# A change to a kernel

A Trainium2 kernel in Tile. Each change is traced through the code before it is run; then its result is given, and at the end why.

## The inputs

The reference program's inputs, by name, type and shape:

~~~text
L0_attn_x: float32 [8, 512, 128]
L0_attn_W_q: float32 [128, 128]
L0_attn_b_q: float32 [128]
L0_attn_W_k: float32 [128, 128]
L0_attn_b_k: float32 [128]
L0_attn_W_v: float32 [128, 128]
L0_attn_b_v: float32 [128]
L0_attn_W_o: float32 [128, 128]
L0_attn_b_o: float32 [128]
L0_attn_rel_k_table: float32 [5, 8]
L0_attn_rel_v_table: float32 [5, 8]
L0_ffn_Wqkv: float32 [6, 128, 3072]
L0_ffn_q_scale: float32 [6, 64]
L0_ffn_k_scale: float32 [6, 64]
L0_ffn_Wo: float32 [6, 1024, 128]
L0_ffn_ln_g: float32 [6, 128]
L0_ffn_ln_b: float32 [6, 128]
L0_ffn_W1: float32 [6, 128, 682]
L0_ffn_b1: float32 [6, 682]
L0_ffn_W2: float32 [6, 341, 128]
L0_ffn_b2: float32 [6, 128]
~~~

## The kernel

This version passes the check below. Parts that the changes do not touch are left out, as marked.

~~~python
import math
from contextlib import ExitStack
import numpy as np
import concourse.bass as bass
import concourse.tile as tile
from concourse import mybir
from concourse._compat import with_exitstack
from concourse.masks import make_identity
F32 = mybir.dt.float32
F32R = mybir.dt.float32r
BF16 = mybir.dt.bfloat16
I32 = mybir.dt.int32
AF = mybir.ActivationFunctionType
ALU = mybir.AluOpType
AX = mybir.AxisListType
PSUM = bass.MemoryType.PSUM
P = 128
B, S, E = 8, 512, 128
NT = S // P
NEG = -1.0e30
AH, AD = 16, 8
INV = 1.0 / math.sqrt(AD)
DEPTH = 6
H, D = 16, 64
INNER = H * D
W = 32
AHEAD_B = 600
AHEAD_F = 0
NW = P // W
QK_SCALE = 8.0
DFF = int(E * 4 * 2 / 3)
FCH = [(c, min(P, DFF - c)) for c in range(0, DFF, P)]
LN_EPS = 1e-5
RSQRT = float(0x5F3759DF)
def rsqrt(nc, y, x, t):
    nc.vector.tensor_scalar(y.bitcast(I32), x.bitcast(I32), -0.5, RSQRT, ALU.mult, ALU.add)
    for _ in range(3):
        nc.vector.tensor_mul(t, x, y)
        nc.vector.scalar_tensor_tensor(t, t, -0.5, y, ALU.mult, ALU.mult)
        nc.vector.scalar_tensor_tensor(y, t, 1.5, y, ALU.add, ALU.mult)
@with_exitstack
def kernel_body(ctx: ExitStack, tc: tile.TileContext, i: dict, out: bass.AP):
    nc = tc.nc
    const = ctx.enter_context(tc.tile_pool(name="const", bufs=1))
    state = ctx.enter_context(tc.tile_pool(name="state", bufs=1))
    ident = const.tile([P, P], F32, name="ident")
    make_identity(nc, ident)
    ident_b = const.tile([P, P], BF16, name="ident_b")
    nc.vector.tensor_copy(ident_b, ident)
    xt = state.tile([P, B, S + 1], F32, name="xt")
    nc.vector.memset(xt[:, :, 0:1], 0.0)
    rel_attention(tc, i, ident, ident_b, xt, out)
    local_layers(tc, i, ident, ident_b, xt, out)
@with_exitstack
def rel_attention(ctx: ExitStack, tc, i, ident, ident_b, xt, out):
    nc = tc.nc
    cp = ctx.enter_context(tc.tile_pool(name="a_const", bufs=1))
    p2 = ctx.enter_context(tc.tile_pool(name="a_p2", bufs=2))
    p4 = ctx.enter_context(tc.tile_pool(name="a_p4", bufs=4))
    p8 = ctx.enter_context(tc.tile_pool(name="a_p8", bufs=8))
    ps_s = ctx.enter_context(tc.tile_pool(name="a_s", bufs=2, space=PSUM))
    ps_t = ctx.enter_context(tc.tile_pool(name="a_t", bufs=3, space=PSUM))
    ps_o = ctx.enter_context(tc.tile_pool(name="a_o", bufs=1, space=PSUM))
    masks = []
    for n in ("a_mask", "a_maskT"):
        f = p2.tile([P, P + 1], F32, name="a_mask_f")
        nc.sync.dma_start(out=f, in_=i[n])
        m = cp.tile([P, P + 1], BF16, name=n)
        nc.vector.tensor_copy(m, f)
        masks.append(m)
    mask, maskT = masks
    first = cp.tile([P, 1], F32, name="a_first")
    nc.sync.dma_start(out=first, in_=i["a_first"])
    wqkv = cp.tile([P, 3, E], F32, name="a_wqkv")
    for n, w in enumerate(("W_q", "W_k", "W_v")):
        nc.sync.dma_start(out=wqkv[:, n, :], in_=i[w])
    wo = cp.tile([P, E], F32, name="a_wo")
    nc.sync.dma_start(out=wo, in_=i["W_o"])
    bias = {}
    for name, src, rel in (
        ("q", "b_q", None),
        ("k0", "b_k", ("rel_k", 0)),
        ("k1", "b_k", ("rel_k", 1)),
        ("k2", "b_k", ("rel_k", 2)),
        ("v0", "b_v", ("rel_v", 0)),
        ("v1", "b_v", ("rel_v", 1)),
        ("v2", "b_v", ("rel_v", 2)),
        ("o", "b_o", None),
    ):
        t = cp.tile([P, E], F32, name=f"a_bias_{name}")
        nc.sync.dma_start(out=t, in_=i[src].partition_broadcast(P))
        if rel is not None:
            r = cp.tile([P, AD], F32, name=f"a_rel_{name}")
            nc.sync.dma_start(out=r, in_=i[rel[0]][rel[1]].partition_broadcast(P))
            t3 = t.rearrange("p (h d) -> p h d", d=AD)
            nc.vector.tensor_add(t3, t3, r.unsqueeze(1).to_broadcast([P, AH, AD]))
        bias[name] = t
    vpads = []
    for n in range(2):
        v = cp.tile([P, NT, AH, 32], F32, name=f"a_v{n}")
        nc.gpsimd.memset(v, 0.0)
        nc.gpsimd.memset(v[:, :, :, AD : AD + 1], 1.0)
        vpads.append(v)
    qs, ks = [], []
    for n in range(2 * NT):
        t = cp.tile([P, AH, 32], F32, name=f"a_qs{n}")
        nc.gpsimd.memset(t, 0.0)
        qs.append(t)
    for n in range(2):
        t = cp.tile([P, AH, 32], F32, name=f"a_ks{n}")
        nc.gpsimd.memset(t, 0.0)
        nc.gpsimd.memset(t[:, :, 3 * AD : 3 * AD + 2], 1.0)
        ks.append(t)
    def heads(t):
        return t.rearrange("p (h d) -> p h d", d=AD)
    def wide(t):
        return t.unsqueeze(2).to_broadcast([P, AH, AD])
    def twice(t):
        return heads(t).unsqueeze(2).to_broadcast([P, AH, 2, AD])
    def turn(src, dst, t):
        tr = ps_t.tile([P, 4, P], F32, name="a_turn_ps", tag="t")
        for g in range(4):
            nc.tensor.transpose(
                tr[:, g, :], src[:, 4 * g : 4 * g + 4, :].rearrange("p h r -> p (h r)"), ident
            )
        nc.scalar.copy(dst[:, :, t * P : (t + 1) * P], tr)
    def prepare(b):
        st = {"own": [], "v": [], "b": b}
        x = st["x"] = p2.tile([P, NT, E], F32, name="a_x")
        nc.sync.dma_start(out=x, in_=i["x"][b].rearrange("(t p) e -> p t e", p=P))
        bn = p2.tile([P, NT, 6], F32, name="a_bn")
        mv = p2.tile([P, NT, 2], F32, name="a_mv")
# ... lines 133 to 135 left out
        var = p2.tile([P, NT], F32, name="a_var")
        nc.vector.tensor_scalar_add(var, mv[:, :, 1], LN_EPS)
        rstd = p2.tile([P, NT], F32, name="a_rstd")
        rsqrt(nc, rstd, var, p2.tile([P, NT], F32, name="a_rt"))
        tr = ps_t.tile([P, S], F32, name="a_xn_ps", tag="t")
        for t in range(NT):
            xn = p2.tile([P, E], F32, name="a_xn")
            nc.vector.tensor_scalar(
                xn, x[:, t, :], mv[:, t, 0:1], rstd[:, t : t + 1], ALU.subtract, ALU.mult
            )
            nc.tensor.transpose(tr[:, t * P : (t + 1) * P], xn, ident)
        nc.scalar.copy(xt[:, b, 1 : S + 1], tr)
        nc.gpsimd.tensor_add(x, x, bias["o"].unsqueeze(1).to_broadcast([P, NT, E]))
        st["qT"] = p2.tile([P, 4, S], F32R, name="a_qT")
        st["kT"] = p2.tile([P, 4, S], F32R, name="a_kT")
        vs = vpads[b % 2]
        for t in range(NT):
            ps = ps_t.tile([P, 3, E], F32, name="a_tok_ps", tag="t")
            nc.tensor.matmul(
                ps.rearrange("p a e -> p (a e)"),
                lhsT=xt[:, b, 1 + t * P : 1 + (t + 1) * P],
                rhs=wqkv.rearrange("p a e -> p (a e)"),
                start=True,
                stop=True,
            )
            q = p2.tile([P, E], F32, name="a_q")
            k0 = p2.tile([P, E], F32, name="a_k0")
            k2 = p2.tile([P, E], F32, name="a_k2")
            v2 = p8.tile([P, E], F32, name="a_v2")
            nc.vector.tensor_add(q, ps[:, 0, :], bias["q"])
            nc.vector.tensor_add(k0, ps[:, 1, :], bias["k0"])
            nc.vector.tensor_add(k2, ps[:, 1, :], bias["k2"])
            nc.vector.tensor_add(v2, ps[:, 2, :], bias["v2"])
            nc.vector.tensor_add(vs[:, t, :, 0:AD], heads(ps[:, 2, :]), heads(bias["v0"]))
            ps1 = ps_t.tile([P, 2, E], F32, name="a_tok1_ps", tag="t")
            nc.tensor.matmul(
                ps1.rearrange("p a e -> p (a e)"),
                lhsT=xt[:, b, t * P : (t + 1) * P],
                rhs=wqkv[:, 1:3, :].rearrange("p a e -> p (a e)"),
                start=True,
                stop=True,
            )
            k1 = p2.tile([P, E], F32, name="a_k1")
            v1 = p8.tile([P, E], F32, name="a_v1")
            nc.vector.tensor_add(k1, ps1[:, 0, :], bias["k1"])
            nc.vector.tensor_add(v1, ps1[:, 1, :], bias["v1"])
            st["v"].append((v1, v2))
            qr, kr = qs[(b % 2) * NT + t], ks[t % 2]
            hi = qr[:, :, 0 : 2 * AD].rearrange("p h (a d) -> p h a d", a=2)
            nc.scalar.copy(hi.bitcast(F32R), twice(q))
            nc.vector.tensor_sub(
                qr[:, :, 2 * AD : 3 * AD].bitcast(F32R), heads(q), qr[:, :, 0:AD]
            )
            hi = kr[:, :, 0 : 4 * AD].rearrange("p h (a d) -> p h a d", a=4)[:, :, 0:3:2, :]
            nc.scalar.copy(hi.bitcast(F32R), twice(k0))
            nc.vector.tensor_sub(kr[:, :, AD : 2 * AD].bitcast(F32R), heads(k0), kr[:, :, 0:AD])
            turn(qr, st["qT"], t)
            turn(kr, st["kT"], t)
            s = p8.tile([P, 2, AH], F32, name="a_s")
            nc.gpsimd.tensor_mul(k1, k1, q)
            nc.gpsimd.tensor_mul(k2, k2, q)
            nc.vector.tensor_reduce(s[:, 0, :], heads(k1), AX.X, ALU.add)
            nc.vector.tensor_reduce(s[:, 1, :], heads(k2), AX.X, ALU.add)
            if t == 0:
                nc.vector.tensor_scalar_add(s[:, 0, :], s[:, 0, :], first)
            st["own"].append(s)
        return st
    def maxima(st):
        b = st["b"]
        st["qmT"] = p2.tile([P, 4, S], F32R, name="a_qmT")
        for t in range(NT):
            n_keys = (t + 1) * P
            k0 = max(t * P - 1, 0)
            mx = p2.tile([P, AH], F32, name="a_mx")
            for g in range(4):
                for j in range(0, 4, 2):
                    sc = ps_s.tile([P, 2, S], F32, name="a_sc_ps")
                    for a in range(2):
                        r = 32 * (j + a)
                        nc.tensor.matmul(
                            sc[:, a, :n_keys],
                            lhsT=st["qT"][r : r + 3 * AD, g, t * P : (t + 1) * P],
                            rhs=st["kT"][r : r + 3 * AD, g, :n_keys],
                            start=True,
                            stop=False,
                            skip_group_check=True,
                        )
                        nc.tensor.matmul(
                            sc[:, a, k0:n_keys],
                            lhsT=ident_b,
                            rhs=mask[:, P + 1 - (n_keys - k0) :],
                            start=False,
                            stop=True,
                            skip_group_check=True,
                        )
                    h = 4 * g + j
                    nc.vector.reduce_max(mx[:, h : h + 2], sc[:, :, :n_keys], axis=AX.X)
            s, qr = st["own"][t], qs[(b % 2) * NT + t]
            nc.vector.tensor_max(mx, mx, s[:, 0, :])
            nc.vector.tensor_max(mx, mx, s[:, 1, :])
            nm = p2.tile([P, AH], F32, name="a_nm")
            nc.vector.tensor_scalar_mul(nm, mx, -1.0)
            hi = qr[:, :, 3 * AD]
            nc.vector.tensor_copy(hi.bitcast(F32R), nm)
            nc.vector.tensor_sub(qr[:, :, 3 * AD + 1].bitcast(F32R), nm, hi)
            turn(qr, st["qmT"], t)
            nc.vector.tensor_add(s, s, nm.unsqueeze(1).to_broadcast([P, 2, AH]))
            nc.scalar.activation(s, s, AF.Exp, scale=INV)
    def values(st):
        vs = vpads[st["b"] % 2]
        st["o"] = p2.tile([P, 4, S], F32, name="a_ou")
        later = []
        for g in range(4):
            o = ps_o.tile([P, S], F32, name="a_o_ps")
            for c in range(NT):
                n = S - c * P
                prs = []
                for j in range(4):
                    r = slice(32 * j, 32 * j + 3 * AD + 2)
                    ps = ps_t.tile([P, S], F32, name="a_st_ps", tag="t")
                    nc.tensor.matmul(
                        ps[:, :n],
                        lhsT=st["kT"][r, g, c * P : (c + 1) * P],
                        rhs=st["qmT"][r, g, c * P :],
                        start=True,
                        stop=False,
                        skip_group_check=True,
                    )
                    m = min(n, P + 1)
                    nc.tensor.matmul(
                        ps[:, :m],
                        lhsT=ident_b,
                        rhs=maskT[:, :m],
                        start=False,
                        stop=True,
                        skip_group_check=True,
                    )
                    pr = p8.tile([P, S], F32, name="a_p")
                    nc.scalar.activation(pr[:, :n], ps[:, :n], AF.Exp, scale=INV)
                    prs.append(pr)
                later.append((g, c, n, prs, o))
                if len(later) > 1:
                    product(st, vs, *later.pop(0))
        for step in later:
            product(st, vs, *step)
    def product(st, vs, g, c, n, prs, o):
        for j, pr in enumerate(prs):
            nc.tensor.matmul(
                o[32 * j : 32 * j + 32, c * P :],
                lhsT=vs[:, c, 4 * g + j, :],
                rhs=pr[:, :n],
                start=(c == 0),
                stop=(c == NT - 1),
                skip_group_check=True,
            )
        if c == NT - 1:
            nc.vector.tensor_copy(st["o"][:, g, :], o)
    def join(st, t):
        s, (v1, v2) = st["own"][t], st["v"][t]
        tr = ps_t.tile([P, 4, P], F32, name="a_ou_ps", tag="t")
        for g in range(4):
            nc.tensor.transpose(tr[:, g, :], st["o"][:, g, t * P : (t + 1) * P], ident)
        got = tr.rearrange("p g (h d) -> p (g h) d", d=32)
        rs = p2.tile([P, AH], F32, name="a_rs")
        nc.vector.tensor_add(rs, s[:, 0, :], s[:, 1, :])
        nc.vector.tensor_add(rs, rs, got[:, :, AD])
        nc.vector.reciprocal(rs, rs)
        nc.gpsimd.tensor_mul(heads(v1), heads(v1), wide(s[:, 0, :]))
        nc.gpsimd.tensor_mul(heads(v2), heads(v2), wide(s[:, 1, :]))
        nc.gpsimd.tensor_add(v1, v1, v2)
        o = p2.tile([P, E], F32, name="a_o")
        nc.vector.tensor_add(heads(o), got[:, :, 0:AD], heads(v1))
        nc.vector.tensor_mul(heads(o), heads(o), wide(rs))
        tr = ps_t.tile([P, P], F32, name="a_oT_ps", tag="t")
        nc.tensor.transpose(tr, o, ident)
        oT = p2.tile([P, P], F32, name="a_oT")
        nc.scalar.copy(oT, tr)
        y = ps_t.tile([P, E], F32, name="a_y_ps", tag="t")
        nc.tensor.matmul(y, lhsT=oT, rhs=wo, start=True, stop=True)
        at = st["x"][:, t, :]
        nc.vector.tensor_add(at, at, y)
        if t == NT - 1:
            nc.sync.dma_start(
                out=out[st["b"]].rearrange("(t p) e -> p t e", p=P), in_=st["x"]
            )
    st = prepare(0)
    for b in range(B):
        maxima(st)
        after = prepare(b + 1) if b + 1 < B else None
        values(st)
        for t in range(NT):
            join(st, t)
        st = after
@with_exitstack
def local_layers(ctx: ExitStack, tc, i, ident, ident_b, xt, out):
    nc = tc.nc
    cp = ctx.enter_context(tc.tile_pool(name="b_const", bufs=1))
    wp = ctx.enter_context(tc.tile_pool(name="b_w", bufs=2))
    w1p = ctx.enter_context(tc.tile_pool(name="b_w1", bufs=1))
    p1 = ctx.enter_context(tc.tile_pool(name="b_p1", bufs=1))
    p2 = ctx.enter_context(tc.tile_pool(name="b_p2", bufs=2))
    p3 = ctx.enter_context(tc.tile_pool(name="b_p3", bufs=3))
    vp = ctx.enter_context(tc.tile_pool(name="b_vw", bufs=10))
    ps_qk = ctx.enter_context(tc.tile_pool(name="b_qk", bufs=2, space=PSUM))
    ps_sc = ctx.enter_context(tc.tile_pool(name="b_sc", bufs=2, space=PSUM))
    ps_x = ctx.enter_context(tc.tile_pool(name="b_x", bufs=4, space=PSUM))
    mask_f = p1.tile([P, 2, NW, 2 * W], F32, name="mask_f", tag="fsq")
    nc.sync.dma_start(out=mask_f, in_=i["b_mask"])
    masks = cp.tile([P, 2, NW, 2 * W], BF16, name="masks")
    nc.vector.tensor_copy(masks, mask_f)
    ones = cp.tile([P, P], F32, name="ones")
    nc.vector.memset(ones, 1.0)
    mean_w = cp.tile([P, P], F32, name="mean_w")
    nc.vector.memset(mean_w, 1.0 / E)
    last = {}
    def in_turn(step):
        ins = step.ins
        if "any" in last:
            tc.add_manual_dep(
                ins,
                last["any"].name,
                mybir.DependencyInfo(mybir.DependencyClass.NoSync, mybir.DependencyReason.DATA),
                reason="one table at a time",
            )
        last["any"] = ins
    def split(hi, lo, x, lo_engine=None):
        nc.scalar.copy(hi, x)
        (lo_engine or nc.vector).tensor_sub(lo, x, hi.bitcast(F32))
    def product(ps, lhs, rhs):
        (ah, al), (bh, bl) = lhs, rhs
        nc.tensor.matmul(ps, lhsT=ah, rhs=bh, start=True, stop=False)
        nc.tensor.matmul(ps, lhsT=ah, rhs=bl, start=False, stop=False)
        nc.tensor.matmul(ps, lhsT=al, rhs=bh, start=False, stop=True)
    def load(l):
        w = {}
        raw = wp.tile([P, 2 * DFF], F32, name="w1", bufs=1)
        nc.sync.dma_start(out=raw, in_=i["W1"][l])
        w["1"] = [wp.tile([P, 2 * DFF], F32R, name=f"w1_{k}", bufs=1) for k in ("hi", "lo")]
        split(*w["1"], raw)
        w["2"] = wp.tile([P, len(FCH), E], F32, name="w2", bufs=1)
        for n, (c, m) in enumerate(FCH):
            nc.sync.dma_start(out=w["2"][:m, n, :], in_=i["W2"][l, c : c + m, :])
        w["g"] = wp.tile([P, 3], F32, name="wg")
        for n, k in enumerate(("ln_g", "ln_b", "b2")):
            nc.sync.dma_start(out=w["g"][:, n : n + 1], in_=i[k][l].unsqueeze(1))
        w["b1"] = wp.tile([P, 2, len(FCH)], F32, name="wb1")
# ... lines 382 to 388 left out
    def load_tables(l):
        sc = wp.tile([P, 4, D], F32, name="wsc", bufs=1)
# ... lines 391 to 394 left out
        rot = wp.tile([P, 4, NT, D], F32, name="wrot")
# ... lines 396 to 401 left out
    def load_projection(l, n):
        halves = []
        for c in (2 * n, 2 * n + 1):
            raw = wp.tile([P, 512], F32, name="wqk_raw")
            nc.sync.dma_start(out=raw, in_=i["Wqk"][l, c])
            hi = w1p.tile([P, 512], F32R, name=f"wqk_hi{c}")
            lo = w1p.tile([P, 512], F32R, name=f"wqk_lo{c}")
            split(hi, lo, raw)
            halves.append((hi, lo))
        return halves
    def load_values(l):
        wv = p1.tile([P, INNER], F32, name="wv_raw")
        nc.sync.dma_start(out=wv, in_=i["Wv"][l])
        wo = p1.tile([P, H // 2, E], F32, name="wo_raw")
        nc.sync.dma_start(out=wo, in_=i["Wo"][l].rearrange("(c p) e -> p c e", p=P))
        wvT = p3.tile([P, H // 2, P], F32, name="wvT", tag="wide")
        for c in range(2):
            tr = ps_x.tile([P, 4, P], F32, name="wvT_ps", tag="x")
# ... lines 420 to 424 left out
        hi = w1p.tile([P, 4, 4, E], F32R, name="wvo_hi")
        lo = w1p.tile([P, 4, 4, E], F32R, name="wvo_lo")
# ... lines 427 to 429 left out
        for p in range(2):
            r = slice(D * p, D * p + D)
            for g in range(2):
                ps = ps_x.tile([P, 4, P], F32, name="wvo_ps", tag="x")
# ... lines 434 to 442 left out
                if (p, g) != (0, 0):
                    yield
    def shift_copy(dst, b, engine):
        engine(dst[0 : E // 2, :], xt[0 : E // 2, b, 1 : S + 1])
        engine(dst[E // 2 : E, :], xt[E // 2 : E, b, 0:S])
    def shifted(b):
        hi = p2.tile([P, S], F32R, name="xs_hi")
        lo = p2.tile([P, S], F32R, name="xs_lo")
        shift_copy(hi, b, nc.scalar.copy)
        for r, c in ((slice(0, E // 2), slice(1, S + 1)), (slice(E // 2, E), slice(0, S))):
            nc.vector.tensor_sub(lo[r, :], xt[r, b, c], hi[r, :].bitcast(F32))
        return hi, lo
    def halves(xs, t):
        return [x[:, t * P : (t + 1) * P] for x in xs]
    def project(n, part):
        l, b, t = tiles[n]
        if part == 0:
            ready[n] = {"ss": p2.tile([P, 2, H], F32, name="ss")}
        xs, w, ss = streams[l, b], projections[l, part], ready[n]["ss"]
        cos, sin = (
            tables[l][:, 2 * part + m, t, :].rearrange("p (a d) -> p a d", a=2) for m in range(2)
        )
        def wide(x):
            return x.unsqueeze(1).to_broadcast([P, H, D // 2])
        q = p2.tile([P, H, 2, D // 2], F32, name="q", bufs=4)
        v = p3.tile([P, H, 2, D // 2], F32, name="rot", tag="wide")
        sq = p2.tile([P, 2, H, D // 2], F32, name="sq")
        for a in range(2):
            ps = ps_qk.tile([P, H, D // 2], F32, name="qk_ps")
            product(ps.rearrange("p h d -> p (h d)"), halves(xs, t), w[a])
            nc.vector.tensor_mul(q[:, :, a], ps, wide(cos[:, a, :]))
            nc.vector.tensor_mul(v[:, :, 1 - a], ps, wide(sin[:, 1 - a, :]))
            with tc.high_priority(offset=AHEAD_B):
                nc.scalar.activation(sq[:, a], ps, AF.Square)
        nc.gpsimd.tensor_add(q, q, v)
        nc.vector.tensor_reduce(
            ss[:, part, :], sq.rearrange("p a h d -> p h a d"), AX.XY, ALU.add
        )
        ready[n][part] = q.rearrange("p h a d -> p h (a d)")
        if part == 0:
            return
        nc.vector.tensor_scalar_max(ss, ss, 1e-24)
        r = p2.tile([P, 2, H], F32, name="rn")
        rsqrt(nc, r, ss, p2.tile([P, 2, H], F32, name="rn_t"))
        for m in range(2):
            q = ready[n][m]
            nc.gpsimd.tensor_mul(q, q, r[:, m, :].unsqueeze(2).to_broadcast([P, H, D]))
    def key_tile():
        return p2.tile([P, H // 2, W + P], F32, name="kT", bufs=3)
    def turn_q(n):
        turned[n] = {"q": p2.tile([P, H // 2, P], F32, name="qT")}
        turn(ready[n][0], [(turned[n]["q"], slice(0, P))])
    def turn_k(n):
        t = tiles[n][2]
        kT = keyed.pop(n, None)
        if kT is None:
            kT = key_tile()
            nc.vector.memset(kT[:, :, 0:W], 0.0)
        to = [(kT[:, :, W : W + P], slice(0, P))]
        if t + 1 < NT:
            keyed[n + 1] = key_tile()
            to.append((keyed[n + 1][:, :, 0:W], slice(P - W, P)))
        turn(ready.pop(n)[1], to)
        turned[n]["k"] = kT
    def turn(q, dst):
        for c in range(2):
            tr = ps_x.tile([P, 4, P], F32, name="qkT_ps", tag="x")
            for m in range(4):
                hp = 4 * c + m
                nc.tensor.transpose(
                    tr[:, m, :], q[:, 2 * hp : 2 * hp + 2, :].rearrange("p h d -> p (h d)"), ident
                )
            with tc.high_priority(offset=AHEAD_B):
                for to, of in dst:
                    nc.scalar.copy(to[:, 4 * c : 4 * c + 4, :], tr[:, :, of])
    def scores(n, p):
        t = tiles[n][2]
        if p == 0:
            probs[n] = {
                "pr": p2.tile([P, 2, 2, NW, 2 * W], F32, name="pr"),
                "mx": p2.tile([P, 2, 2, NW], F32, name="mx"),
                "sm": p2.tile([P, 2 * 2 * NW], F32, name="sm"),
            }
        pr, mx, sm = (probs[n][k] for k in ("pr", "mx", "sm"))
        qT, kT = turned[n]["q"], turned[n]["k"]
        mask = masks[:, 0 if t == 0 else 1].rearrange("p w k -> p (w k)")
        ps = ps_sc.tile([P, 2, NW, 2 * W], F32, name="sc_ps")
# ... lines 530 to 568 left out
        pT = p2.tile([P, 2, 2, NW, 2, W], F32, name="pT")
# ... lines 570 to 573 left out
    def values(n, js):
        l, b, t = tiles[n]
        if js[0] == 0:
            valued[n] = [vp.tile([P, 2, 2, E], F32, name="vw") for _ in range(NW)]
        for j in js:
            ps = ps_x.tile([P, 512], F32, name="v_ps", tag="x")
            product(ps, halves(streams[l, b], t), joint[l][j])
            v = p3.tile([P, 512], F32, name="v")
            with tc.high_priority(offset=AHEAD_B):
                nc.scalar.copy(v, ps)
            for w in range(NW):
                nc.sync.dma_start(
                    out=valued[n][w][32 * j : 32 * j + 32].rearrange("p a g e -> p (a g e)"),
                    in_=v[W * w : W * w + W, :],
                )
    def attend(n):
        t, pT = tiles[n][2], probs.pop(n)
        y = ps_x.tile([P, E], F32, name="y_ps", tag="x")
# ... lines 592 to 605 left out
        ys = p2.tile([P, E], F32, name="ys")
# ... lines 607 to 609 left out
    def add(n):
        l, b, t = tiles[n]
        yT = ps_x.tile([P, P], F32, name="yT_ps", tag="x")
        nc.tensor.transpose(yT, attended.pop(n), ident)
        at = xt[:, b, 1 + t * P : 1 + (t + 1) * P]
        nc.vector.tensor_add(at, at, yT)
    def feed_forward(l, b, w):
        yield
        xs = p1.tile([P, S], F32, name="fx")
        shift_copy(xs, b, nc.vector.tensor_copy)
        mean = ps_x.tile([P, S], F32, name="mean_ps", tag="x")
# ... lines 621 to 624 left out
        sq = p1.tile([P, S], F32, name="fsq")
        nc.scalar.activation(sq, xs, AF.Square)
        var = ps_x.tile([P, NT], F32, name="var_ps", tag="x")
# ... lines 628 to 635 left out
        ve = p1.tile([P, NT], F32, name="ve")
        nc.vector.tensor_scalar_add(ve, var, LN_EPS)
        rstd = p1.tile([P, NT], F32, name="rstd")
        rsqrt(nc, rstd, ve, p1.tile([P, NT], F32, name="rstd_t"))
# ... lines 640 to 642 left out
        dg = p1.tile([P, NT, P], F32, name="dg", tag="fsq")
# ... lines 644 to 648 left out
        wide = ps_x.tile([P, S], F32, name="rstd_ps", tag="x")
# ... lines 650 to 656 left out
        hi = p1.tile([P, S], F32R, name="fx_hi")
        lo = p1.tile([P, S], F32R, name="fx_lo")
# ... lines 659 to 662 left out
        for n, (c, m) in enumerate(FCH):
            gate = ps_x.tile([P, S], F32, name="gate_ps", tag="x")
# ... lines 665 to 667 left out
        for n, (c, m) in enumerate(FCH):
            h = p3.tile([P, S], F32, name="h")
# ... lines 670 to 676 left out
        for n, (c, m) in enumerate(FCH):
            h = hidden[n]
            val = ps_x.tile([P, S], F32, name="val_ps", tag="x")
# ... lines 680 to 686 left out
        y = ps_x.tile([P, S], F32, name="f_ps", tag="x")
# ... lines 688 to 695 left out
        at = xt[:, b, 1 : S + 1]
# ... lines 697 to 699 left out
    def finish(b):
        res = p1.tile([P, NT, E], F32, name="res", tag="fsq")
        rows = out[b].rearrange("(t p) e -> p t e", p=P)
        nc.sync.dma_start(out=res, in_=rows)
        tr = ps_x.tile([P, NT, P], F32, name="fin_ps", tag="x")
        for t in range(NT):
            nc.tensor.transpose(tr[:, t, :], xt[:, b, 1 + t * P : 1 + (t + 1) * P], ident)
        nc.vector.tensor_add(res, res, tr)
        nc.sync.dma_start(out=rows, in_=res)
# ... lines 709 to 712 left out
    def have(n):
        return 0 <= n < len(tiles)
    with tc.manual_schedule(engines={nc.tensor.engine}):
# ... lines 716 to 718 left out
        for n in range(-2, len(tiles) + 2):
# ... lines 720 to 731 left out
            def step_on():
                with tc.high_priority(offset=AHEAD_F):
                    for x in steps + making:
                        next(x, None)
            def projection(part):
                if have(n + 2):
                    project(n + 2, part)
                    if new_layer is not None:
                        projections[new_layer, part] = load_projection(new_layer, part)
            def if_any(m, step, *args):
                if have(m):
                    step(m, *args)
# ... lines 744 to 774 left out
    scale = base[None, :] ** ((pos - S // 2) / (W // 2)).astype(np.float64)[:, None]
# ... lines 776 to 793 left out
def kernel(**inputs):
# ... lines 795 to 799 left out
    qT = np.arange(P + 1)[None, :]
# ... lines 801 to 814 left out
    wqkv = given["L0_ffn_Wqkv"]
# ... lines 816 to 821 left out
    feeds, args = {}, {}
    for n, a in arrays.items():
        feeds[f"in_{n}"] = a
        args[n] = nc.dram_tensor(
            f"in_{n}", a.shape, mybir.dt.from_np(a.dtype), kind="ExternalInput"
        ).ap()
    out = nc.dram_tensor("out_0", (B, S, E), F32, kind="ExternalOutput").ap()
# ... lines 829 to 833 left out
~~~

## The check

Each version is built for the chip and then run in the instruction-level simulator with its race detector on. The run must end, and the outputs must be finite and agree with the reference within bounds. A version can fail by a data race, a semaphore race, a deadlock, NaN or inf, wrong values, a read of memory that it has not written, or a refusal by the build. The simulator fills memory that was never written with NaN and refuses most reads of bytes that still belong to an earlier tile. Tile gives a tile its slot at its first write; tiles of one tag take their slots in the order in which the code first writes them, while other ready work may be reordered; a deadlock over slots is found when the kernel is built. The race detector takes semaphore waits and drains, with what follows from them, as order. Queue order serves between TensorE's matmuls and transposes, except in the row-tile case below; on another engine it does not order a compute instruction's write after an earlier compute instruction's read, whatever the distance. It also counts as data races, when nothing orders them, two engines on one PSUM bank and 32-partition quadrant, reads included; two matmuls from different row tiles of one tiling mode into one bank and quadrant; and two Pool instructions in which different Q7 cores both read or both write the same 16 partitions, the cores being counted from each operand's start partition. A wait on an engine's compute instruction covers its earlier compute instructions. Most reads of SBUF or PSUM bytes last written under another tensor's name are refused, padding included.

## Change 1, to the kernel above

~~~diff
--- before.py
+++ after.py
@@ -56,26 +56,29 @@
     nc = tc.nc
     cp = ctx.enter_context(tc.tile_pool(name="a_const", bufs=1))
     p2 = ctx.enter_context(tc.tile_pool(name="a_p2", bufs=2))
+    p3 = ctx.enter_context(tc.tile_pool(name="a_p3", bufs=3))
     p4 = ctx.enter_context(tc.tile_pool(name="a_p4", bufs=4))
-    p8 = ctx.enter_context(tc.tile_pool(name="a_p8", bufs=8))
-    ps_s = ctx.enter_context(tc.tile_pool(name="a_s", bufs=2, space=PSUM))
-    ps_t = ctx.enter_context(tc.tile_pool(name="a_t", bufs=3, space=PSUM))
+    p6 = ctx.enter_context(tc.tile_pool(name="a_p6", bufs=6))
+    p9 = ctx.enter_context(tc.tile_pool(name="a_p9", bufs=9))
+    ps_s = ctx.enter_context(tc.tile_pool(name="a_s", bufs=3, space=PSUM))
+    ps_e = ctx.enter_context(tc.tile_pool(name="a_e", bufs=2, space=PSUM))
+    ps_t = ctx.enter_context(tc.tile_pool(name="a_t", bufs=2, space=PSUM))
     ps_o = ctx.enter_context(tc.tile_pool(name="a_o", bufs=1, space=PSUM))
-    masks = []
-    for n in ("a_mask", "a_maskT"):
-        f = p2.tile([P, P + 1], F32, name="a_mask_f")
-        nc.sync.dma_start(out=f, in_=i[n])
-        m = cp.tile([P, P + 1], BF16, name=n)
-        nc.vector.tensor_copy(m, f)
-        masks.append(m)
-    mask, maskT = masks
-    first = cp.tile([P, 1], F32, name="a_first")
-    nc.sync.dma_start(out=first, in_=i["a_first"])
+    work = {}
+    def rows(x, b):
+        return x[b].rearrange("(t p) e -> p t e", p=P)
+    def fetch(b):
+        x = p2.tile([P, NT, E], F32, name="a_x", bufs=1)
+        nc.sync.dma_start(out=x, in_=rows(i["x"], b))
+        work[b] = {"x": x, "own": [], "v": [], "kv": [], "q": [], "p": {}}
+    def fetch_again(b):
+        x = work[b]["x"] = p2.tile([P, NT, E], F32, name="a_res", bufs=1)
+        nc.sync.dma_start(out=x, in_=rows(i["x"], b))
+        nc.gpsimd.tensor_add(x, x, bias["o"].unsqueeze(1).to_broadcast([P, NT, E]))
+    fetch(0)
     wqkv = cp.tile([P, 3, E], F32, name="a_wqkv")
     for n, w in enumerate(("W_q", "W_k", "W_v")):
-        nc.sync.dma_start(out=wqkv[:, n, :], in_=i[w])
-    wo = cp.tile([P, E], F32, name="a_wo")
-    nc.sync.dma_start(out=wo, in_=i["W_o"])
+        nc.scalar.dma_start(out=wqkv[:, n, :], in_=i[w])
     bias = {}
     for name, src, rel in (
         ("q", "b_q", None),
@@ -91,18 +94,24 @@
         nc.sync.dma_start(out=t, in_=i[src].partition_broadcast(P))
         if rel is not None:
             r = cp.tile([P, AD], F32, name=f"a_rel_{name}")
-            nc.sync.dma_start(out=r, in_=i[rel[0]][rel[1]].partition_broadcast(P))
+            nc.scalar.dma_start(out=r, in_=i[rel[0]][rel[1]].partition_broadcast(P))
             t3 = t.rearrange("p (h d) -> p h d", d=AD)
-            nc.vector.tensor_add(t3, t3, r.unsqueeze(1).to_broadcast([P, AH, AD]))
+            nc.gpsimd.tensor_add(t3, t3, r.unsqueeze(1).to_broadcast([P, AH, AD]))
         bias[name] = t
-    vpads = []
-    for n in range(2):
-        v = cp.tile([P, NT, AH, 32], F32, name=f"a_v{n}")
-        nc.gpsimd.memset(v, 0.0)
-        nc.gpsimd.memset(v[:, :, :, AD : AD + 1], 1.0)
-        vpads.append(v)
+    masks = []
+    for n in ("a_mask", "a_maskT"):
+        f = p2.tile([P, P + 1], F32, name="a_mask_f", bufs=1)
+        nc.sync.dma_start(out=f, in_=i[n])
+        m = cp.tile([P, P + 1], BF16, name=n)
+        nc.gpsimd.tensor_copy(m, f)
+        masks.append(m)
+    mask, maskT = masks
+    first = cp.tile([P, 1], F32, name="a_first")
+    nc.sync.dma_start(out=first, in_=i["a_first"])
+    wo = cp.tile([P, E], F32, name="a_wo")
+    nc.sync.dma_start(out=wo, in_=i["W_o"])
     qs, ks = [], []
-    for n in range(2 * NT):
+    for n in range(4):
         t = cp.tile([P, AH, 32], F32, name=f"a_qs{n}")
         nc.gpsimd.memset(t, 0.0)
         qs.append(t)
@@ -111,23 +120,41 @@
         nc.gpsimd.memset(t, 0.0)
         nc.gpsimd.memset(t[:, :, 3 * AD : 3 * AD + 2], 1.0)
         ks.append(t)
+    qt, qz = [], []
+    for n in range(2):
+        t = cp.tile([P, 4, 4, P], F32R, name=f"a_qt{n}")
+        nc.vector.memset(t.bitcast(F32), 0.0)
+        qt.append(t)
+    for n in range(2):
+        t = cp.tile([P, 4, 4, S], F32R, name=f"a_qz{n}")
+        for j in range(4):
+            nc.gpsimd.memset(t[:, j].bitcast(F32), 0.0)
+        qz.append(t)
+    vpads = []
+    for n in range(2):
+        v = cp.tile([P, NT, AH, 32], F32, name=f"a_v{n}")
+        nc.gpsimd.memset(v, 0.0)
+        nc.gpsimd.memset(v[:, :, :, AD : AD + 1], 1.0)
+        vpads.append(v)
     def heads(t):
         return t.rearrange("p (h d) -> p h d", d=AD)
     def wide(t):
         return t.unsqueeze(2).to_broadcast([P, AH, AD])
     def twice(t):
         return heads(t).unsqueeze(2).to_broadcast([P, AH, 2, AD])
-    def turn(src, dst, t):
+    def turn(src):
         tr = ps_t.tile([P, 4, P], F32, name="a_turn_ps", tag="t")
         for g in range(4):
             nc.tensor.transpose(
                 tr[:, g, :], src[:, 4 * g : 4 * g + 4, :].rearrange("p h r -> p (h r)"), ident
             )
-        nc.scalar.copy(dst[:, :, t * P : (t + 1) * P], tr)
-    def prepare(b):
-        st = {"own": [], "v": [], "b": b}
-        x = st["x"] = p2.tile([P, NT, E], F32, name="a_x")
-        nc.sync.dma_start(out=x, in_=i["x"][b].rearrange("(t p) e -> p t e", p=P))
+        return tr
+    def spread(dst, cols, tr):
+        for j in range(4):
+            r = slice(32 * j, 32 * j + 32)
+            nc.scalar.copy(dst[r, j, :, cols], tr[r])
+    def norm(b):
+        x = work[b]["x"]
         bn = p2.tile([P, NT, 6], F32, name="a_bn")
         mv = p2.tile([P, NT, 2], F32, name="a_mv")
         for t in range(NT):
@@ -145,156 +172,171 @@
             )
             nc.tensor.transpose(tr[:, t * P : (t + 1) * P], xn, ident)
         nc.scalar.copy(xt[:, b, 1 : S + 1], tr)
-        nc.gpsimd.tensor_add(x, x, bias["o"].unsqueeze(1).to_broadcast([P, NT, E]))
-        st["qT"] = p2.tile([P, 4, S], F32R, name="a_qT")
-        st["kT"] = p2.tile([P, 4, S], F32R, name="a_kT")
-        vs = vpads[b % 2]
-        for t in range(NT):
-            ps = ps_t.tile([P, 3, E], F32, name="a_tok_ps", tag="t")
+    def project(b, t):
+        w = work[b]
+        ps = ps_t.tile([P, 3, E], F32, name="a_tok_ps", tag="t")
+        nc.tensor.matmul(
+            ps.rearrange("p a e -> p (a e)"),
+            lhsT=xt[:, b, 1 + t * P : 1 + (t + 1) * P],
+            rhs=wqkv.rearrange("p a e -> p (a e)"),
+            start=True,
+            stop=True,
+        )
+        kv = p4.tile([P, 2, E], F32, name="a_kv")
+        nc.scalar.copy(kv, ps[:, 1:3, :])
+        q = p2.tile([P, E], F32, name="a_q")
+        nc.vector.tensor_add(q, ps[:, 0, :], bias["q"])
+        kv1 = p4.tile([P, 2, E], F32, name="a_kv1")
+        if t == 0:
+            nc.gpsimd.memset(kv1[0:1], 0.0)
+        else:
+            nc.sync.dma_start(out=kv1[0:1], in_=w["kv"][t - 1][0][P - 1 : P])
+        nc.sync.dma_start(out=kv1[1:P], in_=kv[0 : P - 1])
+        w["kv"].append((kv, kv1))
+        k0 = p2.tile([P, E], F32, name="a_k0")
+        nc.gpsimd.tensor_add(k0, kv[:, 0, :], bias["k0"])
+        qr, kr = qs[t], ks[t % 2]
+        nc.gpsimd.memset(qr[:, :, 3 * AD : 3 * AD + 2], 0.0)
+        hi = qr[:, :, 0 : 2 * AD].rearrange("p h (a d) -> p h a d", a=2)
+        nc.scalar.copy(hi.bitcast(F32R), twice(q))
+        nc.vector.tensor_sub(qr[:, :, 2 * AD : 3 * AD].bitcast(F32R), heads(q), qr[:, :, 0:AD])
+        hi = kr[:, :, 0 : 4 * AD].rearrange("p h (a d) -> p h a d", a=4)[:, :, 0:3:2, :]
+        nc.scalar.copy(hi.bitcast(F32R), twice(k0))
+        nc.vector.tensor_sub(kr[:, :, AD : 2 * AD].bitcast(F32R), heads(k0), kr[:, :, 0:AD])
+        w["q"].append(q)
+    def own(b, t):
+        w = work[b]
+        q, (kv, kv1) = w["q"][t], w["kv"][t]
+        k1 = p2.tile([P, E], F32, name="a_k1")
+        k2 = p2.tile([P, E], F32, name="a_k2")
+        nc.gpsimd.tensor_add(k1, kv1[:, 0, :], bias["k1"])
+        nc.gpsimd.tensor_add(k2, kv[:, 0, :], bias["k2"])
+        s = p9.tile([P, 2, AH], F32, name="a_s")
+        nc.gpsimd.tensor_mul(k1, k1, q)
+        nc.gpsimd.tensor_mul(k2, k2, q)
+        nc.vector.tensor_reduce(s[:, 0, :], heads(k1), AX.X, ALU.add)
+        nc.vector.tensor_reduce(s[:, 1, :], heads(k2), AX.X, ALU.add)
+        if t == 0:
+            nc.vector.tensor_scalar_add(s[:, 0, :], s[:, 0, :], first)
+        w["own"].append(s)
+    def turn_qk(b, t):
+        w = work[b]
+        if t == 0:
+            w["kT"] = p3.tile([P, 4, S], F32R, name="a_kT")
+        spread(qt[t % 2], slice(0, P), turn(qs[t]))
+        nc.scalar.copy(w["kT"][:, :, t * P : (t + 1) * P], turn(ks[t % 2]))
+    def maxima(b, t, g):
+        w = work[b]
+        if g == 0:
+            w["mx"] = p2.tile([P, AH], F32, name="a_mx")
+        n = (t + 1) * P
+        m = {1: 4, 2: 2, 3: 1, 4: 1}[t + 1]
+        first_key = max(t * P - 1, 0)
+        width = n - first_key
+        for j in range(0, 4, m):
+            sc = ps_s.tile([P, S], F32, name="a_sc_ps")
+            sc = sc[:, : m * n].rearrange("p (a k) -> p a k", a=m)
+            for a in range(m):
+                nc.tensor.matmul(
+                    sc[:, a, :],
+                    lhsT=qt[t % 2][:, j + a, g, :],
+                    rhs=w["kT"][:, g, :n],
+                    start=True,
+                    stop=False,
+                    skip_group_check=True,
+                )
             nc.tensor.matmul(
-                ps.rearrange("p a e -> p (a e)"),
-                lhsT=xt[:, b, 1 + t * P : 1 + (t + 1) * P],
-                rhs=wqkv.rearrange("p a e -> p (a e)"),
-                start=True,
+                sc[:, :, first_key:],
+                lhsT=ident_b,
+                rhs=mask[:, P + 1 - width :].unsqueeze(1).to_broadcast([P, m, width]),
+                start=False,
                 stop=True,
-            )
-            q = p2.tile([P, E], F32, name="a_q")
-            k0 = p2.tile([P, E], F32, name="a_k0")
-            k2 = p2.tile([P, E], F32, name="a_k2")
-            v2 = p8.tile([P, E], F32, name="a_v2")
-            nc.vector.tensor_add(q, ps[:, 0, :], bias["q"])
-            nc.vector.tensor_add(k0, ps[:, 1, :], bias["k0"])
-            nc.vector.tensor_add(k2, ps[:, 1, :], bias["k2"])
-            nc.vector.tensor_add(v2, ps[:, 2, :], bias["v2"])
-            nc.vector.tensor_add(vs[:, t, :, 0:AD], heads(ps[:, 2, :]), heads(bias["v0"]))
-            ps1 = ps_t.tile([P, 2, E], F32, name="a_tok1_ps", tag="t")
+                skip_group_check=True,
+            )
+            h = 4 * g + j
+            nc.vector.reduce_max(w["mx"][:, h : h + m], sc, axis=AX.X)
+            yield
+    def take_off(b, t):
+        w = work[b]
+        s, mx, qr = w["own"][t], w["mx"], qs[t]
+        nc.vector.tensor_max(mx, mx, s[:, 0, :])
+        nc.vector.tensor_max(mx, mx, s[:, 1, :])
+        nm = p2.tile([P, AH], F32, name="a_nm")
+        nc.vector.tensor_scalar_mul(nm, mx, -1.0)
+        hi = qr[:, :, 3 * AD]
+        nc.vector.tensor_copy(hi.bitcast(F32R), nm)
+        nc.vector.tensor_sub(qr[:, :, 3 * AD + 1].bitcast(F32R), nm, hi)
+        nc.vector.tensor_add(s, s, nm.unsqueeze(1).to_broadcast([P, 2, AH]))
+        nc.scalar.activation(s, s, AF.Exp, scale=INV)
+    def turn_again(b, t):
+        spread(qz[b % 2], slice(t * P, (t + 1) * P), turn(qs[t]))
+    def value(b, t):
+        w = work[b]
+        kv, kv1 = w["kv"][t]
+        nc.gpsimd.tensor_add(
+            vpads[b % 2][:, t, :, 0:AD], heads(kv[:, 1, :]), heads(bias["v0"])
+        )
+        v1 = p9.tile([P, E], F32, name="a_v1")
+        v2 = p9.tile([P, E], F32, name="a_v2")
+        nc.gpsimd.tensor_add(v1, kv1[:, 1, :], bias["v1"])
+        nc.gpsimd.tensor_add(v2, kv[:, 1, :], bias["v2"])
+        w["v"].append((v1, v2))
+    def exponentials(b, g, c):
+        w = work[b]
+        n = S - c * P
+        m = {4: 1, 3: 1, 2: 2, 1: 4}[NT - c]
+        width = min(n, P + 1)
+        prs = []
+        for j in range(0, 4, m):
+            ps = ps_e.tile([P, S], F32, name="a_st_ps")
+            ps = ps[:, : m * n].rearrange("p (a k) -> p a k", a=m)
+            for a in range(m):
+                nc.tensor.matmul(
+                    ps[:, a, :],
+                    lhsT=w["kT"][:, g, c * P : (c + 1) * P],
+                    rhs=qz[b % 2][:, j + a, g, c * P :],
+                    start=True,
+                    stop=False,
+                    skip_group_check=True,
+                )
             nc.tensor.matmul(
-                ps1.rearrange("p a e -> p (a e)"),
-                lhsT=xt[:, b, t * P : (t + 1) * P],
-                rhs=wqkv[:, 1:3, :].rearrange("p a e -> p (a e)"),
-                start=True,
+                ps[:, :, :width],
+                lhsT=ident_b,
+                rhs=maskT[:, :width].unsqueeze(1).to_broadcast([P, m, width]),
+                start=False,
                 stop=True,
-            )
-            k1 = p2.tile([P, E], F32, name="a_k1")
-            v1 = p8.tile([P, E], F32, name="a_v1")
-            nc.vector.tensor_add(k1, ps1[:, 0, :], bias["k1"])
-            nc.vector.tensor_add(v1, ps1[:, 1, :], bias["v1"])
-            st["v"].append((v1, v2))
-            qr, kr = qs[(b % 2) * NT + t], ks[t % 2]
-            hi = qr[:, :, 0 : 2 * AD].rearrange("p h (a d) -> p h a d", a=2)
-            nc.scalar.copy(hi.bitcast(F32R), twice(q))
-            nc.vector.tensor_sub(
-                qr[:, :, 2 * AD : 3 * AD].bitcast(F32R), heads(q), qr[:, :, 0:AD]
-            )
-            hi = kr[:, :, 0 : 4 * AD].rearrange("p h (a d) -> p h a d", a=4)[:, :, 0:3:2, :]
-            nc.scalar.copy(hi.bitcast(F32R), twice(k0))
-            nc.vector.tensor_sub(kr[:, :, AD : 2 * AD].bitcast(F32R), heads(k0), kr[:, :, 0:AD])
-            turn(qr, st["qT"], t)
-            turn(kr, st["kT"], t)
-            s = p8.tile([P, 2, AH], F32, name="a_s")
-            nc.gpsimd.tensor_mul(k1, k1, q)
-            nc.gpsimd.tensor_mul(k2, k2, q)
-            nc.vector.tensor_reduce(s[:, 0, :], heads(k1), AX.X, ALU.add)
-            nc.vector.tensor_reduce(s[:, 1, :], heads(k2), AX.X, ALU.add)
-            if t == 0:
-                nc.vector.tensor_scalar_add(s[:, 0, :], s[:, 0, :], first)
-            st["own"].append(s)
-        return st
-    def maxima(st):
-        b = st["b"]
-        st["qmT"] = p2.tile([P, 4, S], F32R, name="a_qmT")
-        for t in range(NT):
-            n_keys = (t + 1) * P
-            k0 = max(t * P - 1, 0)
-            mx = p2.tile([P, AH], F32, name="a_mx")
-            for g in range(4):
-                for j in range(0, 4, 2):
-                    sc = ps_s.tile([P, 2, S], F32, name="a_sc_ps")
-                    for a in range(2):
-                        r = 32 * (j + a)
-                        nc.tensor.matmul(
-                            sc[:, a, :n_keys],
-                            lhsT=st["qT"][r : r + 3 * AD, g, t * P : (t + 1) * P],
-                            rhs=st["kT"][r : r + 3 * AD, g, :n_keys],
-                            start=True,
-                            stop=False,
-                            skip_group_check=True,
-                        )
-                        nc.tensor.matmul(
-                            sc[:, a, k0:n_keys],
-                            lhsT=ident_b,
-                            rhs=mask[:, P + 1 - (n_keys - k0) :],
-                            start=False,
-                            stop=True,
-                            skip_group_check=True,
-                        )
-                    h = 4 * g + j
-                    nc.vector.reduce_max(mx[:, h : h + 2], sc[:, :, :n_keys], axis=AX.X)
-            s, qr = st["own"][t], qs[(b % 2) * NT + t]
-            nc.vector.tensor_max(mx, mx, s[:, 0, :])
-            nc.vector.tensor_max(mx, mx, s[:, 1, :])
-            nm = p2.tile([P, AH], F32, name="a_nm")
-            nc.vector.tensor_scalar_mul(nm, mx, -1.0)
-            hi = qr[:, :, 3 * AD]
-            nc.vector.tensor_copy(hi.bitcast(F32R), nm)
-            nc.vector.tensor_sub(qr[:, :, 3 * AD + 1].bitcast(F32R), nm, hi)
-            turn(qr, st["qmT"], t)
-            nc.vector.tensor_add(s, s, nm.unsqueeze(1).to_broadcast([P, 2, AH]))
-            nc.scalar.activation(s, s, AF.Exp, scale=INV)
-    def values(st):
-        vs = vpads[st["b"] % 2]
-        st["o"] = p2.tile([P, 4, S], F32, name="a_ou")
-        later = []
-        for g in range(4):
-            o = ps_o.tile([P, S], F32, name="a_o_ps")
-            for c in range(NT):
-                n = S - c * P
-                prs = []
-                for j in range(4):
-                    r = slice(32 * j, 32 * j + 3 * AD + 2)
-                    ps = ps_t.tile([P, S], F32, name="a_st_ps", tag="t")
-                    nc.tensor.matmul(
-                        ps[:, :n],
-                        lhsT=st["kT"][r, g, c * P : (c + 1) * P],
-                        rhs=st["qmT"][r, g, c * P :],
-                        start=True,
-                        stop=False,
-                        skip_group_check=True,
-                    )
-                    m = min(n, P + 1)
-                    nc.tensor.matmul(
-                        ps[:, :m],
-                        lhsT=ident_b,
-                        rhs=maskT[:, :m],
-                        start=False,
-                        stop=True,
-                        skip_group_check=True,
-                    )
-                    pr = p8.tile([P, S], F32, name="a_p")
-                    nc.scalar.activation(pr[:, :n], ps[:, :n], AF.Exp, scale=INV)
-                    prs.append(pr)
-                later.append((g, c, n, prs, o))
-                if len(later) > 1:
-                    product(st, vs, *later.pop(0))
-        for step in later:
-            product(st, vs, *step)
-    def product(st, vs, g, c, n, prs, o):
-        for j, pr in enumerate(prs):
+                skip_group_check=True,
+            )
+            pr = p6.tile([P, S], F32, name="a_p")
+            pr = pr[:, : m * n].rearrange("p (a k) -> p a k", a=m)
+            nc.scalar.activation(pr, ps, AF.Exp, scale=INV)
+            prs += [pr[:, a, :] for a in range(m)]
+            yield
+        w["p"][g, c] = prs
+    def product(b, g, c):
+        w = work[b]
+        if (g, c) == (0, 0):
+            w["sum"] = p2.tile([P, 4, S], F32, name="a_ou", bufs=1)
+        if c == 0:
+            w["o"] = ps_o.tile([P, S], F32, name="a_o_ps")
+        o = w["o"]
+        for j, pr in enumerate(w["p"].pop((g, c))):
             nc.tensor.matmul(
                 o[32 * j : 32 * j + 32, c * P :],
-                lhsT=vs[:, c, 4 * g + j, :],
-                rhs=pr[:, :n],
+                lhsT=vpads[b % 2][:, c, 4 * g + j, :],
+                rhs=pr,
                 start=(c == 0),
                 stop=(c == NT - 1),
                 skip_group_check=True,
             )
         if c == NT - 1:
-            nc.vector.tensor_copy(st["o"][:, g, :], o)
-    def join(st, t):
-        s, (v1, v2) = st["own"][t], st["v"][t]
+            nc.vector.tensor_copy(w["sum"][:, g, :], o)
+    def join(b, t):
+        w = work[b]
+        s, (v1, v2) = w["own"][t], w["v"][t]
         tr = ps_t.tile([P, 4, P], F32, name="a_ou_ps", tag="t")
         for g in range(4):
-            nc.tensor.transpose(tr[:, g, :], st["o"][:, g, t * P : (t + 1) * P], ident)
+            nc.tensor.transpose(tr[:, g, :], w["sum"][:, g, t * P : (t + 1) * P], ident)
         got = tr.rearrange("p g (h d) -> p (g h) d", d=32)
         rs = p2.tile([P, AH], F32, name="a_rs")
         nc.vector.tensor_add(rs, s[:, 0, :], s[:, 1, :])
@@ -303,29 +345,65 @@
         nc.gpsimd.tensor_mul(heads(v1), heads(v1), wide(s[:, 0, :]))
         nc.gpsimd.tensor_mul(heads(v2), heads(v2), wide(s[:, 1, :]))
         nc.gpsimd.tensor_add(v1, v1, v2)
-        o = p2.tile([P, E], F32, name="a_o")
-        nc.vector.tensor_add(heads(o), got[:, :, 0:AD], heads(v1))
-        nc.vector.tensor_mul(heads(o), heads(o), wide(rs))
-        tr = ps_t.tile([P, P], F32, name="a_oT_ps", tag="t")
-        nc.tensor.transpose(tr, o, ident)
-        oT = p2.tile([P, P], F32, name="a_oT")
-        nc.scalar.copy(oT, tr)
-        y = ps_t.tile([P, E], F32, name="a_y_ps", tag="t")
-        nc.tensor.matmul(y, lhsT=oT, rhs=wo, start=True, stop=True)
-        at = st["x"][:, t, :]
-        nc.vector.tensor_add(at, at, y)
-        if t == NT - 1:
-            nc.sync.dma_start(
-                out=out[st["b"]].rearrange("(t p) e -> p t e", p=P), in_=st["x"]
-            )
-    st = prepare(0)
+        nc.vector.tensor_add(heads(v2), got[:, :, 0:AD], heads(v1))
+        nc.gpsimd.tensor_mul(heads(v2), heads(v2), wide(rs))
+    def turn_joined(b):
+        w = work[b]
+        tr = ps_t.tile([P, NT, P], F32, name="a_oT_ps", tag="t")
+        for t in range(NT):
+            nc.tensor.transpose(tr[:, t, :], w["v"][t][1], ident)
+        w["oT"] = p2.tile([P, NT, P], F32, name="a_oT", bufs=1)
+        nc.scalar.copy(w["oT"], tr)
+    def give(b):
+        w = work.pop(b)
+        y = ps_t.tile([P, NT, E], F32, name="a_y_ps", tag="t")
+        for t in range(NT):
+            nc.tensor.matmul(y[:, t, :], lhsT=w["oT"][:, t, :], rhs=wo, start=True, stop=True)
+        x = w["x"]
+        nc.vector.tensor_add(x, x, y)
+        nc.sync.dma_start(out=rows(out, b), in_=x)
+    slots = {}
+    def at(u, step, *args):
+        slots.setdefault(u, []).append((step, args))
     for b in range(B):
-        maxima(st)
-        after = prepare(b + 1) if b + 1 < B else None
-        values(st)
+        u = 16 * b
+        if b:
+            at(u - 35, fetch, b)
+        at(u - 29, norm, b)
         for t in range(NT):
-            join(st, t)
-        st = after
+            at(u - 27 + 4 * t, project, b, t)
+            at(u - 25 + 4 * t, own, b, t)
+            at(u - 23 + 4 * t, turn_qk, b, t)
+            at(u - 16 + 4 * t, take_off, b, t)
+            at(u - 15 + 4 * t, turn_again, b, t)
+            at(u - 14 + 4 * t, value, b, t)
+            at(u + 17 + t, join, b, t)
+        at(u + 18, fetch_again, b)
+        at(u + 23, turn_joined, b)
+        at(u + 25, give, b)
+    def run(step, args):
+        step(*args)
+    with tc.manual_schedule(engines={nc.tensor.engine}):
+        for u in range(-40, 16 * B + 26):
+            b, s = divmod(u, 16)
+            exps = exponentials(b, s // 4, s % 4) if 0 <= b < B else iter(())
+            b, k = divmod(u + 20, 16)
+            maxs = maxima(b, k // 4, k % 4) if 0 <= b < B else iter(())
+            other = slots.get(u, [])
+            b, s = divmod(u - 1, 16)
+            if 0 <= b < B:
+                other = [(product, (b, s // 4, s % 4))] + other
+            for n in range(4):
+                next(exps, None)
+                next(maxs, None)
+                if n == 0:
+                    for x in other[:1]:
+                        run(*x)
+                if n == 2:
+                    for x in other[1:]:
+                        run(*x)
+            next(exps, None)
+            next(maxs, None)
 @with_exitstack
 def local_layers(ctx: ExitStack, tc, i, ident, ident_b, xt, out):
     nc = tc.nc
~~~

### Trace

1. Hunks in order.
 - Pools: adds `a_p3`, `a_p6`, `a_p9` and PSUM pool `a_e`. PSUM becomes 3+2+2+1 one-bank slots.
 - Setup: `work`, `fetch` and `fetch_again` are new. Some loads move to the scalar queue. The bias adds and mask casts move to Pool.
 - Constants: `qs` is cut to 4 tiles. Zeroed `qt` (2) and `qz` (2) are new.
 - `turn` returns its PSUM tile, and `spread` copies 32-partition blocks.
 - `prepare` is split into `norm`, `project`, `own`, `turn_qk`, `value`. The `k1`/`v1` rows now come through a DMA shift into `kv1`.
 - `maxima` is a generator keeping its tile in `w["mx"]`. `take_off` and `turn_again` follow it.
 - `exponentials`, `product`, `join`, `turn_joined` and `give` are rewritten.
 - The loop becomes slots `u` from -40, with PE in manual order.

2. Space. PSUM is exactly 8 banks. `sc` and `ps` are [P, 512] F32, which is 2048 bytes, and m*n is 512, 512, 384, 512 for t = 0..3.
 SBUF per partition, padded to 32 bytes:
 - `const` 768 and `xt` 16416.
 - `a_const`: wqkv 1536, bias 4096, rel 192, masks 576, first 32, wo 512, qs 8192, ks 4096, qt 16384, qz 65536, vpads 16384; total 117536.
 - `a_p2`: about 20832, with `a_ou` 8192, `a_x` and `a_res` 4096, `a_oT` 2048, and q/k0/k1/k2/xn 5120.
 - `a_p3` 24576, `a_p4` 8192, `a_p6` 12288, `a_p9` 10368.
 The sum is 210976 against about 208 KiB usable (224 KiB less the 16 KiB scratch, as the Trainium skill's SBUF page gives). It fits, by about 1,800 bytes.

3. Constant-tile reuse, with u = 16b.
 - `qs[t]` is written by `project` at u-27+4t, read at u-23+4t, changed at u-16+4t and read at u-15+4t. The next batch writes it at u-11+4t.
 - `qt[t%2]` is filled at u-23+4t and read until u-17+4t. Tile t+2 refills it at u-15+4t.
 - `qz[b%2]` is filled by u-3 and read u..u+15. Batch b+2 starts filling at u+17.
 All orders agree with program order, from which Tile makes the waits.

4. Could the rotating pools deadlock the fixed PE order?
 - `a_kv`: last read by `value` at u-14+4t, fifth tile at u-11+4t.
 - `a_kT`: batch b is live u-23..u+15, and b+3 first writes at u+25.
 - `a_s`: tile n+9 for t=0 is `own(b+2,1)` at u+11, before `join(b,0)` at u+17. That reduce waits, but the first PE step needing it is `turn_again(b+2,1)` at u+21, after the join.
 - `a_v2`: `value(b+2,1)` at u+22 waits for `turn_joined(b)` at u+23. No PE step between needs that tile.
 - `a_p`: four tiles of the previous step plus one new one precede `product`, against 6 slots.
 No cycle appears.

5. Question: which `mx` does `take_off` read? `maxima` does `if g == 0: w["mx"] = p2.tile(...)`. `take_off` does `s, mx, qr = w["own"][t], w["mx"], qs[t]`. The driver maps `divmod(u + 20, 16)` to (b, k) and calls `maxima(b, k // 4, k % 4)`.
 - At u=-20, k=0: `maxima(0,0,0)`.
 - At u=-17, k=3: `maxima(0,0,3)`, the last for t=0.
 - At u=-16, k=4: `maxima(0,1,0)`, with g == 0.
 `take_off(0,0)` is placed at `u - 16 + 4 * t` = -16, the same slot.

6. Order inside u=-16. `divmod(-17, 16)` gives b=-2, so no product is put in front. Batch 1 places nothing at -16: its fetch is at -19, norm at -13. So `other` holds only `take_off(0,0)`. At n=0 the code runs `next(exps, None)`, `next(maxs, None)`, then `for x in other[:1]`. The generator body therefore starts first. It replaces `w["mx"]`, issues j=0 with m=2, writes `mx[:, 0:2]`, and yields. Then `take_off(0,0)` picks the new tile.

7. Its `nc.vector.tensor_max(mx, mx, s[:, 0, :])` reads all 16 columns. Columns 2..15 of this tile are written only later, by the rest of `maxima(0,1,*)`. The tile is the second `a_mx`, in the second of two slots, and no earlier tile used that slot. Those bytes were never written, so they hold NaN.

8. Would anything close this? Tile orders accesses as the program issues them, so the read comes before the later `reduce_max` writes. No copy of the old `mx` is kept. The t=1 and t=2 steps repeat it: `take_off(0,1)` at u=-12 meets `maxima(0,2,0)`, whose slot previously held the t=0 `mx`. Only t=3 escapes, since at u=-4 the generator belongs to batch 1's `w`. Left alone, a wrong `nm` would spread into `qr` and `qz`. The fault does not depend on any schedule.

9. A second place: PSUM written bits. In `maxima` with t=0, four matmuls with `start=True` go into one bank at columns 0, 128, 256, 384. Then one mask matmul with `start=False` covers all four. The Trainium skill's PSUM page says a first matmul clears the bits of the whole 2 KiB bank over the quadrants it writes. So after a=3 only columns 384..511 have bits set. The mask overwrites a=0..2 instead of adding. `exponentials` does the same for c=2 (m=2) and c=3 (m=4). There the lost scores become 0 or NEG, so the probabilities of those heads are wrong and finite. In `maxima` alone it would mostly shift a stabiliser.

10. Remaining places.
 - `product` starts four groups in different quadrants of `o`, which the same clearing rule leaves independent.
 - `y[:, t, :]` in `give` and the transposes each start and stop without accumulating.
 - `kv1` is covered fully: row 0 by memset or DMA, rows 1..127 by the second DMA.
 - `spread` reads and writes the same partition range.
 - Pool touches only SBUF.
 - The memsets of `qt` and `qz` through an F32 view feed F32R matmuls. The Trainium skill does not say whether the builder objects, so nothing rests on that.
 - `_constants` and `kernel` are partly left out. Feed shapes are not in doubt, since names and uses are kept.

11. Ranking. The build should go through. The first fault met when running should be the read in `take_off(0,0)` of 14 unwritten columns of the next tile's `mx`, before any exponential is formed. It is certain on every schedule. It could be reported as NaN on the way, but its origin is an unwritten read. The overwritten scores of step 9 would come later as wrong values. The forecast is failure by a read of memory not yet written.

Verdict before the run: it reads memory that it has not written, or goes out of bounds (chance of passing: 3 in 100).

### Result

The version read memory that it had not written, or went out of bounds.

~~~text
RuntimeError: Attempt to read data for sbuf tensor a_mx_364 (id: 76) accessed memory that's partially uninitialized
~~~

## Trying a fix

Steps 5 to 7 found it: `a_mx_364` (id 76) is an `a_mx` tile read by `take_off` while only partly written. Its `mx` must be kept per `t`. Step 9's separate fault is mended too: each head's mask matmul must directly follow its scores.

~~~diff
--- before.py
+++ after.py
@@ -229,5 +229,5 @@
         w = work[b]
         if g == 0:
-            w["mx"] = p2.tile([P, AH], F32, name="a_mx")
+            w["mx", t] = p2.tile([P, AH], F32, name="a_mx")
         n = (t + 1) * P
         m = {1: 4, 2: 2, 3: 1, 4: 1}[t + 1]
@@ -246,18 +246,18 @@
                     skip_group_check=True,
                 )
-            nc.tensor.matmul(
-                sc[:, :, first_key:],
-                lhsT=ident_b,
-                rhs=mask[:, P + 1 - width :].unsqueeze(1).to_broadcast([P, m, width]),
-                start=False,
-                stop=True,
-                skip_group_check=True,
-            )
+                nc.tensor.matmul(
+                    sc[:, a, first_key:],
+                    lhsT=ident_b,
+                    rhs=mask[:, P + 1 - width :],
+                    start=False,
+                    stop=True,
+                    skip_group_check=True,
+                )
             h = 4 * g + j
-            nc.vector.reduce_max(w["mx"][:, h : h + m], sc, axis=AX.X)
+            nc.vector.reduce_max(w["mx", t][:, h : h + m], sc, axis=AX.X)
             yield
     def take_off(b, t):
         w = work[b]
-        s, mx, qr = w["own"][t], w["mx"], qs[t]
+        s, mx, qr = w["own"][t], w["mx", t], qs[t]
         nc.vector.tensor_max(mx, mx, s[:, 0, :])
         nc.vector.tensor_max(mx, mx, s[:, 1, :])
@@ -300,12 +300,12 @@
                     skip_group_check=True,
                 )
-            nc.tensor.matmul(
-                ps[:, :, :width],
-                lhsT=ident_b,
-                rhs=maskT[:, :width].unsqueeze(1).to_broadcast([P, m, width]),
-                start=False,
-                stop=True,
-                skip_group_check=True,
-            )
+                nc.tensor.matmul(
+                    ps[:, a, :width],
+                    lhsT=ident_b,
+                    rhs=maskT[:, :width],
+                    start=False,
+                    stop=True,
+                    skip_group_check=True,
+                )
             pr = p6.tile([P, S], F32, name="a_p")
             pr = pr[:, : m * n].rearrange("p (a k) -> p a k", a=m)
~~~

`take_off` now reads the tile whose 16 columns the four finished `maxima` steps wrote. At most two `a_mx` tiles are live, which the two slots hold, so space is unchanged. Each mask matmul adds where its own score matmul has just set the bits, and a later `start=True` leaves finished data alone. The remaining risk is a fault elsewhere in the rewritten schedule that the early stop hid; a pass is likely. Chance of passing: 84 in 100.

The patched version passed the check.

The patched version passed the check; it was not run on a chip. The patch cures both faults and gives up the merged mask matmuls. "each head's mask matmul must directly follow its scores" is too strong: `start=(a == 0)` on the score matmuls would also serve by the clearing rule, keeping one mask matmul per bank (not run). "Its `mx` must be kept per `t`" is too strong as well: a `take_off` run before the first `maxima` step of its slot would still find the finished tile (not run). The mask hunks were not tested alone, so the pass does not prove them needed.

## Why change 1 failed

The check refuses most reads of unwritten bytes, this one included. Before the change `mx` was a local name, filled and consumed in one trip of the `t` loop. A chip could be harmed too: it would subtract leftover bytes and another row tile's partial maxima (not run). A moderate wrong `nm` would cancel in the quotient; NaN or a value far from the true maximum would not.

The trace in hindsight. The forecast was right. Steps 5 to 7 decided it. Recounted: 210976 bytes with about 1,800 to spare, eight PSUM banks, the slot offsets of steps 3 and 4, and the escape of t = 3 at u = -4.

The second fault, step 9, is supported by the Trainium skill's clearing rule, but this version was stopped before any run showed it. That the mask holds 0 or NEG rests on left-out lines, as does step 10's remark on feed shapes.

The result settles that the build accepts the memsets of `qt` and `qz` through F32 views. The pass of the patched version bears out step 4: its rotating pools bring no deadlock.

To carry over. When nested loops become interleaved generators, check every dictionary entry shared between steps: find the first slot where the next trip's producer replaces it, and whether the previous trip's consumer runs after that, later in the same slot or in a later one.
